# A change to a kernel

A Trainium2 kernel in raw Bass. Each change is traced through the code before it is run; then its result is given, and at the end why.

## The inputs

From the reference program:

~~~python
kernel_name = 'mk_sandwich_d1_jaxref_r4_a9de32'
_drawn_inputs = setup_inputs
def setup_inputs(seed: int=0):
    np.random.seed(seed)
    _w = jnp.asarray
    def _L0_attn_setup():
        import jax, jax.numpy as jnp
        import numpy as np
        B, S, D, H = (2, 512, 512, 16)
        HD = D // H
        SCALE = 1.0 / np.sqrt(D).astype(np.float32)
        key = jax.random.key(seed)
        k1, k2, k3 = jax.random.split(key, 3)
        x = jax.random.normal(k1, (B, S, D), dtype=jnp.float32)
        W_qkv = jax.random.normal(k2, (3 * D, D), dtype=jnp.float32) * (1.0 / np.sqrt(D))
        W_proj = jax.random.normal(k3, (D, D), dtype=jnp.float32) * (1.0 / np.sqrt(D))
        return {'x': x, 'W_qkv': W_qkv, 'W_proj': W_proj}
    _L0_attn_in = _L0_attn_setup()
    def _L0_ffn_setup():
        import jax, jax.numpy as jnp
        import numpy as np
        B, S, D = (2, 512, 512)
        MOE_D = 352
        E = 16
        K = 6
        ALPHA = 0.001
        def _moe_forward(x, gate_w, w_gate, w_up, w_down):
            b, s, d = x.shape
            T = b * s
            h = x.reshape(T, d)
            logits = h @ gate_w.T
            scores = jax.nn.softmax(logits.astype(jnp.float32), axis=-1)
            topk_w, topk_idx = jax.lax.top_k(scores, K)
            cw = jnp.zeros((T, E), jnp.float32)
            cw = cw.at[jnp.arange(T)[:, None], topk_idx].add(topk_w)
            y = jnp.zeros((T, d), x.dtype)
            for e in range(E):
                g = h @ w_gate[e].T
                u = h @ w_up[e].T
                out = jax.nn.silu(g) * u @ w_down[e].T
                y = y + cw[:, e:e + 1].astype(x.dtype) * out
            counts = jnp.sum(jax.nn.one_hot(topk_idx.reshape(b, s * K), E, dtype=jnp.float32), axis=1)
            ce = counts * (E / (s * K))
            scores_bse = scores.reshape(b, s, E)
            aux = jnp.mean(jnp.sum(ce * scores_bse.mean(axis=1), axis=1)) * ALPHA
            return (y.reshape(b, s, d), aux)
        key = jax.random.key(seed)
        ks = jax.random.split(key, 5)
        sd = 1.0 / np.sqrt(D)
        sm = 1.0 / np.sqrt(MOE_D)
        return {'x': jax.random.normal(ks[0], (B, S, D), jnp.float32), 'gate_w': jax.random.normal(ks[1], (E, D), jnp.float32) * sd, 'w_gate': jax.random.normal(ks[2], (E, MOE_D, D), jnp.float32) * sd, 'w_up': jax.random.normal(ks[3], (E, MOE_D, D), jnp.float32) * sd, 'w_down': jax.random.normal(ks[4], (E, D, MOE_D), jnp.float32) * sm}
    _L0_ffn_in = _L0_ffn_setup()
    _d = {'L0_attn_x': _L0_attn_in['x'], 'L0_attn_W_qkv': _L0_attn_in['W_qkv'], 'L0_attn_W_proj': _L0_attn_in['W_proj'], 'L0_ffn_gate_w': _L0_ffn_in['gate_w'], 'L0_ffn_w_gate': _L0_ffn_in['w_gate'], 'L0_ffn_w_up': _L0_ffn_in['w_up'], 'L0_ffn_w_down': _L0_ffn_in['w_down']}
    _x0 = _d['L0_attn_x']
    _d['L0_attn_x'] = jax.random.normal(jax.random.fold_in(jax.random.key(seed), 1), (1, 2048, 512), dtype=_x0.dtype)
    del _x0
    return _d
def setup_inputs(seed=0):
    import zlib
    import numpy as np
    out = dict(_drawn_inputs(seed))
    spreads = {}
    factors = {}
    for name, (base, spread) in spreads.items():
        noise = np.random.default_rng([zlib.crc32(name.encode()), seed]).standard_normal(out[name].shape)
        drawn = base * np.exp(spread * noise) if base else spread * noise
        out[name] = jnp.asarray(drawn.astype(out[name].dtype))
    for name, factor in factors.items():
        out[name] = (out[name] * factor).astype(out[name].dtype)
    return out
~~~

## The kernel

This version passes the check below. Parts that the changes do not touch are left out, as marked.

~~~python
from contextlib import ExitStack
import numpy as np
import concourse.bass as bass
from concourse import mybir
F32 = mybir.dt.float32
F32R = mybir.dt.float32r
ALU = mybir.AluOpType
ACT = mybir.ActivationFunctionType
AX_X = mybir.AxisListType.X
P = 128
T, D, H = 2048, 512, 16
HD = D // H
E, F, TOPK = 16, 352, 6
KC = D // P
NT = T // P
NB = 512
NTB = T // NB
# ... lines 18 to 20 left out
LOWEST = -3e38
VW = 2 * HD + 1
PIECE = 256
VPIECES = D // PIECE
QK_PIECES = 2 * D // PIECE
PIECE_UNITS = PIECE // P * NTB
# ... lines 27 to 43 left out
def f32(ap):
    return ap.bitcast(F32)
def one(ap, t):
    return ap[bass.ds(t, 1)].rearrange("a p d -> (a p) d")
def three_passes(nc, out, pairs, chunks, part=None):
    for c in part or range(chunks):
        a_hi, a_lo, b_hi, b_lo = pairs(c)
# ... lines 51 to 56 stand in the diff
        count[0] += 1
        ins.then_inc(step, 1)
        pool.wait_ge(step, count[0])
    make(nc.gpsimd.tensor_copy(ident_r[:], ident[:]))
    make(nc.gpsimd.memset(mask_f[:], 0.0))
    make(nc.gpsimd.affine_select(out=mask_f[:, 0:P], in_=mask_f[:, 0:P], compare_op=ALU.is_ge, fill=MASKED,
                                 base=0, pattern=[[-1, P]], channel_multiplier=1))
    make(nc.gpsimd.tensor_copy(mask_q[:], mask_f[:, 0:P]))
    make(nc.gpsimd.memset(mask_f[:, 0:P], 0.0))
# ... lines 66 to 72 stand in the diff
        spent = []
        def sem(n):
            spent.append(ctx.enter_context(nc.semaphore(n)))
            return spent[-1]
        w_raw = rows[:, 0:12, :].rearrange("p a b -> p (a b)").rearrange("p (k n) -> p k n", k=KC)
        x_in = rows[:, 12:16, :]
        xn = sb("xn", [P, 2, D], F32)
# ... lines 80 to 83 left out
        xt_hi, xt_lo = (multi[:, 0, i * T // 2:(i + 1) * T // 2].rearrange("p (s c q) -> p s c q", s=2, c=KC)
                        for i in range(2))
        xT_hi = sb("xT_hi", [P, KC, T], F32R)
        xT_lo = sb("xT_lo", [P, KC, T], F32R)
# ... lines 88 to 93 stand in the diff
        ident_made, ones_set, masks_step = sem("e_ident_made"), sem("e_ones_set"), sem("e_masks_step")
        x_landed = [sem(f"e_x_landed{i}") for i in range(4)]
        wv_landed, wqk_landed = [sem(f"e_wv_landed{v}") for v in range(VPIECES)], sem("e_wqk_landed")
        stats, aggr, rstd_done = sem("e_stats"), sem("e_aggr"), sem("e_rstd_done")
        veps_done = sem("e_veps_done")
        xn_ready, tp_ready = sem("e_xn_ready"), sem("e_tp_ready")
        xt_hi_done, xt_lo_done, xT_copied = sem("e_xt_hi_done"), sem("e_xt_lo_done"), [sem(f"e_xT_copied{i}") for i in range(2)]
        v_ready, v_hi_done, v_lo_done = sem("e_v_ready"), sem("e_v_hi_done"), sem("e_v_lo_done")
# ... lines 102 to 107 stand in the diff
        def qk_units(eng, unit, before=lambda n: None):
            for q in range(QK_PIECES):
# ... lines 110 to 118 stand in the diff
                                unit(i * 2 + (base + k), k, q, f, i * 2 + k)
        @block.sync
        def _(sp):
            for s in range(4):
                sp.dma_start(x_in[:, s, :], x_dram[s]).then_inc(x_landed[s], 16)
                if s < VPIECES:
                    cols = slice(2 * D + s * PIECE, 2 * D + (s + 1) * PIECE)
                    sp.dma_start(w_raw[:, :, cols], wqkv_dram[:, :, cols]).then_inc(wv_landed[s], 16)
            def tile(t, k):
                if inside(t, 4, NT):
                    sp.wait_ge(xn_ready, t + 1)
                    sp.dma_start(x_in[:, k % 4, :], one(x_dram, t + 4)).then_inc(x_landed[k % 4], 16)
                sp.wait_ge(xt_lo_done, t + 1)
                toks = bass.ds(t * P, P)
                sp.dma_start(f32(xT_hi[:, :, toks]), f32(xt_hi[:, k % 2])).then_inc(xT_copied[k % 2], 16)
                sp.dma_start(f32(xT_lo[:, :, toks]), f32(xt_lo[:, k % 2])).then_inc(xT_copied[k % 2], 16)
                if isinstance(t, int) and t == 3:
# ... lines 136 to 148 stand in the diff
                        for i, part in enumerate(parts):
                            sp.dma_start(f32(multi[i * HD:(i + 1) * HD, stack, :]), qk_dram[part, 0:HD, :]
                                         ).then_inc(head0_landed, 16)
            qk_units(sp, park, first_head)
        @block.gpsimd
        def _(pool):
            nc.gpsimd.memset(ident[:], 0.0).then_inc(ident_made, 1)
# ... lines 156 to 158 left out
            nc.gpsimd.memset(ln_consts[:, 0:1], EPS).then_inc(ident_made, 1)
            nc.gpsimd.memset(ln_consts[:, 1:2], -0.5).then_inc(ident_made, 1)
            pool.wait_ge(ident_made, 4)
            nc.gpsimd.memset(f32(v_all[:, :, :, 2 * HD:VW]), 1.0).then_inc(ones_set, 1)
            def inverse_deviation(t, k):
                pool.wait_ge(aggr, t + 1)
                if inside(t, -1, NT):
                    pool.wait_ge(rstd_done, t)
                nc.gpsimd.tensor_tensor(veps[:], mv[:, k % 2, 1:2], ln_consts[:, 0:1], ALU.add).then_inc(veps_done, 1)
                pool.wait_ge(veps_done, t + 1)
# ... lines 169 to 175 stand in the diff
                nc.gpsimd.tensor_tensor(w_lo[:, slot_of(q), chunk], raw, f32(w_hi[:, slot_of(q), chunk]),
                                        ALU.subtract).then_inc(wqk_lo_done, 1)
            wqk_hi_count = [0]
# ... lines 179 to 185 left out
            for q in range(1, QK_PIECES):
                if 1 <= q <= VPIECES:
                    pool.wait_ge(v_ready, NT)
                if q > VPIECES:
# ... lines 190 to 195 stand in the diff
                act.wait_ge(wv_landed[v], 16)
                nc.scalar.activation(w_hi[:, v], w_raw[:, :, 2 * D + v * PIECE:2 * D + (v + 1) * PIECE],
                                     ACT.Copy).then_inc(wv_hi_done, 1)
            act.wait_ge(ones_set, 1)
            def high_parts(t, k):
                if inside(t, 0, NT):
                    act.wait_ge(tp_ready, t + 1)
                    if inside(t, -2, NT):
                        act.wait_ge(xT_copied[k % 2], (t - k % 2) * 16)
                        act.wait_ge(v_ready, t - 1)
                    nc.scalar.activation(xt_hi[:, k % 2], tp[:, k % 2], ACT.Copy).then_inc(xt_hi_done, 1)
# ... lines 207 to 212 left out
            def unit_high(n, k, q, f, tb):
                act.wait_ge(unit_ready, n + 1)
                if not isinstance(n, int) or n >= 2:
                    act.wait_ge(parked[k], (n - k) * 16)
# ... lines 217 to 219 left out
        def _(dve):
# ... lines 221 to 226 left out
            def normalise(t, k):
                dve.wait_ge(rstd_done, t + 1)
                if inside(t, -2, NT):
                    dve.wait_ge(tp_ready, t - 1)
                nc.vector.tensor_scalar(xn[:, k % 2], x_in[:, k % 4, :], mv[:, k % 2, 0:1], rstd[:, k % 2, 0:1],
                                        ALU.subtract, ALU.mult).then_inc(xn_ready, 1)
            def low_parts(t, k):
# ... lines 234 to 240 left out
                if inside(t, 0, NT):
                    dve.wait_ge(xt_hi_done, t + 1)
                    nc.vector.tensor_tensor(xt_lo[:, k % 2], tp[:, k % 2], f32(xt_hi[:, k % 2]),
                                            ALU.subtract).then_inc(xt_lo_done, 1)
                if inside(t, -1, NT):
                    dve.wait_ge(v_hi_done, t)
                    v_tile = v_all[:, :, bass.ds(t - 1, 1), :].rearrange("p h a c -> p (h a) c")
                    nc.vector.tensor_tensor(v_tile[:, :, HD:2 * HD],
                                            vp[:, (k - 1) % 2, :].rearrange("p (h c) -> p h c", h=H),
                                            f32(v_tile[:, :, 0:HD]), ALU.subtract).then_inc(v_lo_done, 1)
# ... lines 251 to 255 left out
            for v in range(VPIECES):
                dve.wait_ge(wv_hi_done, v + 1)
                nc.vector.tensor_tensor(w_lo[:, v], w_raw[:, :, 2 * D + v * PIECE:2 * D + (v + 1) * PIECE],
                                        f32(w_hi[:, v]), ALU.subtract).then_inc(wv_lo_done, 1)
            stepped(dve, 4, 2, 4, NT + 1, low_parts)
            def unit_low(n, k, q, f, tb):
# ... lines 262 to 267 stand in the diff
            pe.wait_ge(ident_made, 2)
            def transpose_tile(t, k):
                pe.wait_ge(xn_ready, t + 1)
                if inside(t, -2, NT):
                    pe.wait_ge(xt_lo_done, t - 1)
                for c in range(KC):
                    last = nc.tensor.transpose(tp[:, k % 2, c, :], xn[:, k % 2, c * P:(c + 1) * P], ident[:])
                last.then_inc(tp_ready, 1)
            def values(t, k):
                if inside(t, 1, NT):
                    transpose_tile(t + 1, k + 1)
                pe.wait_ge(xt_lo_done, t + 1)
                if isinstance(t, int) and t == 0:
                    pe.wait_ge(wv_lo_done, VPIECES)
                if inside(t, -2, NT):
                    pe.wait_ge(v_lo_done, t - 1)
# ... lines 284 to 289 left out
            def unit(n, k, q, f, tb):
                if isinstance(n, int) and n == 0:
                    for slot in range(2):
                        pe.wait_ge(xT_copied[slot], 32 * NT // 2)
                pe.wait_ge(wqk_lo_done, KC + q)
                if not isinstance(n, int) or n >= 2:
                    pe.wait_ge(unit_lo_done, n - 1)
                cols, toks = slice(f * P, (f + 1) * P), bass.ds(tb * NB, NB)
# ... lines 298 to 303 stand in the diff
NS = len(S_TILES)
J_FIRST = [next(t for t, s in enumerate(S_TILES) if s[0] == j) for j in range(NTB)]
# ... lines 306 to 330 stand in the diff
def hi_dve_tiles(h):
    return HI_DVE_LAST if isinstance(h, int) and h == H - 1 else HI_DVE
def lo_pool_tiles(h):
# ... lines 334 to 346 stand in the diff
        prob = sb("prob", [P, RING, 2, NB], F32)
        prob_hi = sb("prob_hi", [P, RING, 2, NB], F32R)
        prob_lo = sb("prob_lo", [P, RING, 2, NB], F32R)
        o_sb = sb("o_sb", [VW, 2, NB], F32)
        ident_r, mask_q, mask_k = (masks[n] for n in ("ident_r", "mask_q", "mask_k"))
        part_max = sb("part_max", [P, NT, NTB], F32)
        row_max = sb("row_max", [P, NT], F32)
# ... lines 354 to 362 left out
        ones_set, maxima_cleared = sem("a_ones_set"), sem("a_maxima_cleared")
        kq_landed = [head0_landed, sem("a_kq_landed1")]
        v_landed = [sem(f"a_v_landed{p}") for p in range(2)]
        max_a_landed = [sem(f"a_max_a_landed{p}") for p in range(2)]
        max_b_landed = [sem(f"a_max_b_landed{p}") for p in range(2)]
        piece_ready, piece_done = sem("a_piece_ready"), sem("a_piece_done")
        row_max_a, row_max_b = sem("a_row_max_a"), sem("a_row_max_b")
        max_a_out, max_b_out = sem("a_max_a_out"), sem("a_max_b_out")
# ... lines 371 to 374 left out
        max_turned, out_turned, out_stored = sem("a_max_turned"), sem("a_out_turned"), sem("a_out_stored")
        out_read, out_summed, recip_done = sem("a_out_read"), sem("a_out_summed"), sem("a_recip_done")
# ... lines 377 to 383 left out
        def wait_hi(eng, h, t):
            tiles = hi_dve_tiles(h)
            if t in tiles:
                eng.wait_ge(hi_dve, h * len(HI_DVE) + (count_before(tiles, t) + 1))
            else:
                eng.wait_ge(hi_act, h * (NS - len(HI_DVE | WHOLE)) + (t - count_before(tiles | WHOLE, t) + 1))
        def wait_lo(eng, h, t):
            tiles = lo_pool_tiles(h)
            if t in tiles:
                eng.wait_ge(lo_pool, h * len(LO_POOL) + (count_before(tiles, t) + 1))
            else:
                eng.wait_ge(lo_dve, h * (NS - len(LO_POOL | WHOLE)) + (t - count_before(tiles | WHOLE, t) + 1))
        @block.sync
        def _(sp):
            def load_head(h, p):
                for dst, parts in ((ks[p], (2, 3, 2)), (qs[p], (0, 0, 1))):
                    for n, part in enumerate(parts):
                        sp.dma_start(f32(dst[n * HD:(n + 1) * HD, :]),
                                     qk_dram[part, bass.ds(h * HD, HD), :]).then_inc(kq_landed[p], 16)
# ... lines 403 to 405 left out
            def send_max_a(p):
                sp.dma_start(f32(qs[p][ROW_MAX:ROW_MAX + 1, 0:QA * P]).rearrange("a (t q) -> a t q", t=QA),
                             f32(max_rows[:, :])).then_inc(max_a_landed[p], 16)
            def send_max_b(p):
                sp.dma_start(f32(qs[p][ROW_MAX:ROW_MAX + 1, QA * P:T]).rearrange("a (t q) -> a t q", t=NT - QA),
                             f32(max_rows_b[:, :])).then_inc(max_b_landed[p], 16)
            assert [s.num for s in spent] == list(range(spent[0].num, spent[0].num + len(spent)))
            sp.sem_clear(range(spent[0].num, spent[-1].num + 1))
# ... lines 414 to 421 stand in the diff
                        sp.wait_ge(scores_ready, h * NS)
                    load_head(h + 1, 1 - p)
                    if not first:
                        sp.wait_ge(pv_done, h * NS)
                    load_v(h + 1, 1 - p)
# ... lines 427 to 442 stand in the diff
                                        ).then_inc(out_summed, 1)
                pool.wait_ge(out_summed, g + 1)
                pool.wait_ge(recip_done, g + 1)
                nc.gpsimd.tensor_tensor(rows[:, NTB * j:NTB * (j + 1), bass.ds(h * HD, HD)], o_sum[:],
                                        recip[:].to_broadcast([P, NTB, HD]), ALU.mult
                                        ).then_inc(out_stored, 1)
            def head(h, p, visit, first, last):
                for t, (j, kp, c0) in enumerate(S_TILES):
                    if t in lo_pool_tiles(h):
                        pool.wait_ge(prob_ready, h * NS + (t + 1))
                        wait_hi(pool, h, t)
                        nc.gpsimd.tensor_tensor(prob_lo[:, t % RING, :, c0:NB], prob[:, t % RING, :, c0:NB],
                                                f32(prob_hi[:, t % RING, :, c0:NB]), ALU.subtract).then_inc(lo_pool, 1)
                    what = SHARED_AT.get(t)
# ... lines 457 to 463 left out
        def _(act):
            def copy_out(g, j, done):
                act.wait_ge(pv_done, done)
                if not (isinstance(g, int) and g < 2):
                    act.wait_ge(out_turned, g - 1)
                nc.scalar.activation(o_sb[:, j % 2, :], op[0:VW, :], ACT.Copy).then_inc(out_copied, 1)
            def high_part(h, t):
                if t not in hi_dve_tiles(h) | WHOLE:
                    c0 = S_TILES[t][2]
                    act.wait_ge(prob_ready, h * NS + (t + 1))
                    nc.scalar.activation(prob_hi[:, t % RING, :, c0:NB], prob[:, t % RING, :, c0:NB],
# ... lines 475 to 490 stand in the diff
        @block.vector
        def _(dve):
            nc.vector.memset(part_max[:], LOWEST).then_inc(maxima_cleared, 1)
            dve.wait_ge(maxima_cleared, 1)
# ... lines 495 to 510 stand in the diff
                turned = shared[:, 0:NTB * FW].rearrange("p (a c) -> p a c", c=FW)
                if not (isinstance(g, int) and g == 0):
                    dve.wait_ge(out_stored, g)
                nc.vector.reciprocal(recip[:], turned[:, :, 2 * HD:VW]).then_inc(recip_done, 1)
                nc.vector.tensor_copy(o_turned[:], turned[:, :, 0:2 * HD]).then_inc(out_read, 1)
            def high_part(h, t):
                if t in hi_dve_tiles(h):
                    c0 = S_TILES[t][2]
                    dve.wait_ge(prob_ready, h * NS + (t + 1))
                    nc.vector.tensor_copy(prob_hi[:, t % RING, :, c0:NB], prob[:, t % RING, :, c0:NB]).then_inc(hi_dve, 1)
            def low_part(h, t):
                if t in lo_pool_tiles(h) | WHOLE:
                    return
                c0 = S_TILES[t][2]
# ... lines 525 to 540 stand in the diff
                    pieces = [] if last else list(range(sum(PIECES_AT[:t]), sum(PIECES_AT[:t + 1])))
                    for n in pieces[:1]:
                        piece(h + 1, n)
# ... lines 544 to 547 left out
                    for n in pieces[1:3]:
                        piece(h + 1, n)
                    if t >= 1:
                        low_part(h, t - 1)
                    elif not first:
                        low_part(h - 1, NS - 1)
# ... lines 554 to 560 stand in the diff
                    if what == NTB - 1 and not first:
                        read_out(h * NTB - 1)
                    if what in range(NTB - 1):
                        read_out(h * NTB + what)
            heads(dve, head)
            high_part(H - 1, NS - 1)
            low_part(H - 1, NS - 1)
            read_out(H * NTB - 1)
        @block.tensor
        def _(pe):
# ... lines 571 to 578 stand in the diff
                if diagonal:
                    last = nc.tensor.matmul(mp[:, n % 2, k1 - k0 - P:k1 - k0], ident_r[:], mask_q[:],
                                            start=False, stop=True)
# ... lines 582 to 588 stand in the diff
                pe.wait_ge(out_copied, g + 1)
                for q in range(NTB):
                    last = nc.tensor.transpose(shared[:, q * FW:q * FW + VW], o_sb[:, j % 2, q * P:(q + 1) * P],
                                               ident[0:VW, 0:VW])
                last.then_inc(out_turned, 1)
            def times_v(h, p, t, parts=(0, 1)):
# ... lines 595 to 597 left out
                if t in WHOLE:
                    if parts[0] == 0:
                        pe.wait_ge(prob_ready, h * NS + (t + 1))
# ... lines 601 to 607 left out
                for part in parts:
                    (wait_hi, wait_lo)[part](pe, h, t)
# ... lines 610 to 617 left out
            def scores(h, p, t):
                j, kp, c0 = S_TILES[t]
                if not (isinstance(h, int) and h == 0 and t < 2):
                    pe.wait_ge(prob_ready, h * NS + (t - 1))
                for b in range(2):
                    kb = 2 * kp + b
                    diagonal = kp >= 2 * j
                    skipped = P if diagonal and b and not (isinstance(h, int) and h == 0) else 0
                    first = c0 + skipped
                    last = nc.tensor.matmul(sp_[:, t % 2, b, first:NB], ks[p][0:ROW_MAX + 1, kb * P:(kb + 1) * P],
                                            qs[p][0:ROW_MAX + 1, j * NB + first:(j + 1) * NB], start=True, stop=not diagonal)
                    if diagonal:
                        mask = mask_k[:, :] if b and not skipped else mask_k[:, P:2 * P]
# ... lines 631 to 654 stand in the diff
                    for part, ahead in ((0, pieces[:1]), (1, pieces[1:2])):
                        for n in ahead:
                            piece(h + 1, 1 - p, n)
                        if t >= LAG:
                            times_v(h, p, t - LAG, (part,))
                        elif not first:
                            times_v(h - 1, 1 - p, NS - LAG + t, (part,))
# ... lines 662 to 680 stand in the diff
                        pe.wait_ge(out_read, h * NTB + 1)
                        turn_out(h * NTB + 1, 1)
                    if what == "max_a" and not last:
                        pe.wait_ge(out_read, h * NTB + 2)
                        turn_maxima(h + 1, "a")
                    if what == 2:
# ... lines 687 to 693 stand in the diff
                times_v(H - 1, (H - 1) % 2, t)
            pe.wait_ge(out_read, H * NTB - 1)
            turn_out(H * NTB - 1, NTB - 1)
# ... lines 697 to 706 left out
KINDS = ((4, 0, QUADS), (2, QUADS, QUADS + DOUBLES), (1, QUADS + DOUBLES, QUADS + DOUBLES + SINGLES))
# ... lines 708 to 710 left out
    order = [1] * FORCED
# ... lines 712 to 719 left out
ENTRY = [LISTED + b if b < FORCED else
# ... lines 721 to 733 left out
KIND_AT = 32
JUST_UNDER = -(1.0 - 1e-5)
BATCHES = ((0, 4), (4, 8), (8, 11), (11, 14), (14, 16))
# ... lines 737 to 748 left out
ID_RING, AHEAD = 12, 4
# ... lines 750 to 766 left out
def shared_space(ctx, nc, big, parts):
    with ExitStack() as inner:
        small = [inner.enter_context(nc.sbuf_tensor(*part)) for part in parts]
    return small, [ctx.enter_context(nc.sbuf_tensor(*one)) for one in big]
def stage_route_experts(nc, x_dram, wproj_landed, w_dram, h_dram, acc_dram, list_dram, chosen_dram, out_dram, rows, flat, ident, ln_consts):
    with ExitStack() as ctx:
        sb = lambda n, s, d: ctx.enter_context(nc.sbuf_tensor(n, s, d))
        pb = lambda n, s: ctx.enter_context(nc.psum_tensor(n, s, F32))
        sem = lambda n: ctx.enter_context(nc.semaphore(n))
# ... lines 776 to 872 left out
        def table_entry(table, b):
            at = next(KIND_AT * k + ENTRY[b] - lo for k, (n, lo, hi) in enumerate(KINDS) if lo <= ENTRY[b] < hi)
# ... lines 875 to 893 left out
        def _(sp):
# ... lines 895 to 947 left out
            for b in range(FORCED, BLOCKS):
                if b + AHEAD < BLOCKS:
                    done = b + AHEAD - ID_RING
# ... lines 951 to 969 left out
        def _(pool):
# ... lines 971 to 1065 left out
            for q in range(NT // 2):
                lo, hi = 2 * q, 2 * q + 2
                if q < 4:
                    dst = flat[:, lo * D:hi * D].rearrange("p (n d) -> p n d", n=2)
                elif q < 7:
                    dst = late[:, lo - 8:hi - 8, :]
# ... lines 1072 to 1086 left out
        def _(act):
# ... lines 1088 to 1229 left out
        def _(dve):
# ... lines 1231 to 1247 left out
            def route_first(b):
                lo, hi = BATCHES[b]
                n, tiles = hi - lo, slice(lo, hi)
# ... lines 1251 to 1259 left out
            def route_rest(b):
                lo, hi = BATCHES[b]
                n, tiles = hi - lo, slice(lo, hi)
# ... lines 1263 to 1289 left out
            def code_batch(b):
                lo, hi = BATCHES[b]
                n, tiles = hi - lo, slice(lo, hi)
# ... lines 1293 to 1461 left out
            for q in range(NT // 4):
# ... lines 1463 to 1465 left out
                for t in range(4 * q, 4 * q + 4):
                    dve.wait_ge(centred, t + 1)
                    nc.vector.scalar_tensor_tensor(rows[:, t, :], final_tile(t), rstd[:, t, 0:1], rows[:, t, :],
                                                   ALU.mult, ALU.add).then_inc(out_ready, 1)
        @block.tensor
        def _(pe):
# ... lines 1472 to 1495 left out
            def router_logits(s):
# ... lines 1497 to 1500 left out
                at = (s - BATCHES[b][0]) * P
# ... lines 1502 to 1529 left out
            def list_tokens(s):
                pe.wait_ge(lane_done, TOPK * (s + 1))
                if s in EDGES_POOL:
                    pe.wait_ge(edge_pool, TOPK * (EDGES_POOL.index(s) + 1))
                else:
                    pe.wait_ge(edge_act, EDGE_ITEMS.index((s, TOPK - 1)) + 1)
# ... lines 1536 to 1637 left out
def build_layer(nc, x, wqkv, wproj, wgate, wexp, out):
    qk_dram = nc.dram_tensor("qk_parts", [4, D, T], F32, kind="Internal").ap()
# ... lines 1640 to 1643 left out
    x_tiles = x.rearrange("(n p) d -> n p d", p=P)
    out_tiles = out.rearrange("(n p) d -> n p d", p=P)
    with ExitStack() as ctx:
        rows = ctx.enter_context(nc.sbuf_tensor("rows", [P, NT, D], F32))
        ident = ctx.enter_context(nc.sbuf_tensor("ident", [P, P], F32))
        ln_consts = ctx.enter_context(nc.sbuf_tensor("ln_consts", [P, 2], F32))
        with nc.sbuf_tensor("multi", [P, 2, T], F32R) as multi:
# ... lines 1651 to 1656 stand in the diff
            masks = {n: early.enter_context(nc.sbuf_tensor(n, shape, dtype)) for n, shape, dtype in (
                ("ident_r", [P, P], F32R),
                ("mask_q", [P, P], F32R),
# ... lines 1660 to 1668 stand in the diff
    import concourse.bacc as bacc
    from concourse.bass_utils import run_bass_kernel_spmd
# ... lines 1671 to 1691 left out
~~~

## The check

Each version is built for the chip and then run in the instruction-level simulator with its race detector on. The run must end, and the outputs must be finite and agree with the reference within bounds. A version can fail by a data race, a semaphore race, a deadlock, NaN or inf, wrong values, a read of memory that it has not written, or a refusal by the build. The simulator fills memory that was never written with NaN and refuses most reads of bytes that still belong to an earlier tile.

## Change 1, to the kernel above

~~~diff
--- before.py
+++ after.py
@@ -51,6 +51,28 @@
         for n, (a, b) in enumerate(((a_hi, b_hi), (a_hi, b_lo), (a_lo, b_hi))):
             last = nc.tensor.matmul(out, a, b, start=c == n == 0, stop=c == chunks - 1 and n == 2)
     return last
+PIECES = [(qb, kb) for qb in range(NT) for kb in range(qb // 4 + 1)]
+NPC = len(PIECES)
+QA = 12
+NPC_A = sum(1 for qb, _ in PIECES if qb < QA)
+K_ROWS, ROW_MAX = 3 * HD, 3 * HD
+KQ_LOADS = 6
+QK_ORDER = (2, 0, 3, 1)
+MASK_STEPS = 7
+HEAD0_FROM = 19
+HEAD0_UNITS = 11
+def head0_pieces(n):
+    i = n - HEAD0_FROM
+    if not 0 <= i < HEAD0_UNITS:
+        return range(0)
+    return range(i * NPC // HEAD0_UNITS, (i + 1) * NPC // HEAD0_UNITS)
+def piece_keys(n):
+    qb, kb = PIECES[n]
+    return qb, kb, kb * NB, min((kb + 1) * NB, (qb + 1) * P)
+def head0_ready(part):
+    return (NPC_A if part == "a" else NPC) - 1
+def head0_turned_at(n):
+    return [part for part in "ab" if head0_ready(part) in head0_pieces(n - 1)]
 def attention_constants(nc, pool, step, ident, ident_r, mask_q, mask_k, mask_f):
     count = [0]
     def make(ins):
@@ -66,7 +88,7 @@
     make(nc.gpsimd.affine_select(out=mask_f[:], in_=mask_f[:], compare_op=ALU.is_ge, fill=MASKED,
                                  base=-P, pattern=[[1, 2 * P]], channel_multiplier=-1))
     make(nc.gpsimd.tensor_copy(mask_k[:], mask_f[:]))
-def stage_embed_qkv(nc, x_dram, wqkv_dram, rows, v_all, ident, ln_consts, qk_dram, multi, head0_landed, parked, masks):
+def stage_embed_qkv(nc, x_dram, wqkv_dram, rows, v_all, ident, ln_consts, qk_dram, multi, head0_landed, head0_max_landed, parked, masks):
     with ExitStack() as ctx:
         sb = lambda n, s, d: ctx.enter_context(nc.sbuf_tensor(n, s, d))
         pb = lambda n, s: ctx.enter_context(nc.psum_tensor(n, s, F32))
@@ -88,6 +110,9 @@
         w_hi = sb("e_w_hi", [P, 3, KC, PIECE], F32R)
         w_lo = sb("e_w_lo", [P, 3, KC, PIECE], F32R)
         qk_hi, qk_lo = x_in[:, 0:2, :].bitcast(F32R), x_in[:, 2:4, :].bitcast(F32R)
+        part_max = xn[:, 1, 0:NT * NTB].rearrange("p (t k) -> p t k", t=NT)
+        row_max = xn[:, 1, NT * NTB:NT * NTB + NT]
+        max_a, max_b = (xn[0:n, 1, at:at + P].bitcast(F32R) for n, at in ((QA, P), (NT - QA, 2 * P)))
         tp = pb("e_tp", [P, 2, KC, P])
         vp = pb("e_vp", [P, 2, NB])
         qp = pb("e_qp", [P, 2, NB])
@@ -102,6 +127,9 @@
         wv_hi_done, wv_lo_done = sem("e_wv_hi_done"), sem("e_wv_lo_done")
         wqk_hi_done, wqk_lo_done = sem("e_wqk_hi_done"), sem("e_wqk_lo_done")
         unit_ready, unit_hi_done, unit_lo_done = sem("e_unit_ready"), sem("e_unit_hi"), sem("e_unit_lo")
+        maxima_cleared, piece_ready, piece_done = sem("e_maxima_cleared"), sem("e_piece_ready"), sem("e_piece_done")
+        head0_ones = sem("e_head0_ones")
+        row_max_done, max_turned, max_out = sem("e_row_max_done"), sem("e_max_turned"), sem("e_max_out")
         block = ctx.enter_context(nc.Block())
         def slot_of(q):
             return (VPIECES + q) % 3
@@ -110,9 +138,9 @@
                 for f in range(PIECE // P):
                     base = (q * (PIECE // P) + f) * NTB
                     before(base)
-                    if base == 0:
-                        for n in range(NTB):
-                            unit(n, n % 2, q, f, n)
+                    if base == 0 or base >= QK_PIECES // 2 * PIECE_UNITS:
+                        for tb in range(NTB):
+                            unit(base + tb, tb % 2, q, f, tb)
                     else:
                         with eng.Fori(0, NTB // 2) as i:
                             for k in range(2):
@@ -136,13 +164,21 @@
                     sp.dma_start(w_raw[:, :, 0:2 * D], wqkv_dram[:, :, 0:2 * D]).then_inc(wqk_landed, 16)
             stepped(sp, 4, 2, 4, NT, tile)
             def park(n, k, q, f, tb):
-                which, row = 1 - q // 2, (q % 2) * PIECE + f * P
+                which, row = QK_ORDER[q] // 2, (QK_ORDER[q] % 2) * PIECE + f * P
                 sp.wait_ge(unit_lo_done, n + 1)
                 for part, src in enumerate((qk_hi, qk_lo)):
                     sp.dma_start(qk_dram[2 * which + part, row:row + P, bass.ds(tb * NB, NB)],
                                  f32(src[:, k, :])).then_inc(parked[k], 16)
+                if isinstance(n, int):
+                    for part in head0_turned_at(n - 1):
+                        send_maxima(part)
+            def send_maxima(part):
+                src, lo, hi = (max_a, 0, QA) if part == "a" else (max_b, QA, NT)
+                sp.wait_ge(max_out, 1 if part == "a" else 2)
+                sp.dma_start(f32(multi[ROW_MAX:ROW_MAX + 1, 1, lo * P:hi * P]).rearrange("a (t q) -> a t q", t=hi - lo),
+                             f32(src)).then_inc(head0_max_landed, 16)
             def first_head(n):
-                for at, stack, parts in ((PIECE_UNITS, 0, (2, 3, 2)), (3 * PIECE_UNITS, 1, (0, 0, 1))):
+                for at, stack, parts in ((PIECE_UNITS, 0, (2, 3, 2)), (2 * PIECE_UNITS, 1, (0, 0, 1))):
                     if n == at:
                         for k in range(2):
                             sp.wait_ge(parked[k], 16 * n)
@@ -169,7 +205,7 @@
                 nc.gpsimd.tensor_tensor(rstd[:, k % 2], veps[:], ln_consts[:, 1:2], ALU.pow).then_inc(rstd_done, 1)
             def split(q, chunk):
                 done = wqk_hi_count[0] = wqk_hi_count[0] + 1
-                src = (q + QK_PIECES // 2) % QK_PIECES
+                src = QK_ORDER[q]
                 raw = w_raw[:, chunk, src * PIECE:(src + 1) * PIECE]
                 nc.gpsimd.tensor_copy(w_hi[:, slot_of(q), chunk], raw).then_inc(wqk_hi_done, 1)
                 pool.wait_ge(wqk_hi_done, done)
@@ -190,6 +226,9 @@
                     pool.wait_ge(unit_ready, (q - 2) * PIECE_UNITS)
                 split(q, slice(0, KC))
             attention_constants(nc, pool, masks_step, ident, mask_f=xn[:, 0, 0:2 * P], **masks)
+            for slot in range(2):
+                pool.wait_ge(xT_copied[slot], 32 * NT // 2)
+            nc.gpsimd.memset(f32(multi[ROW_MAX:ROW_MAX + 1, 0, :]), 1.0).then_inc(head0_ones, 1)
         @block.scalar
         def _(act):
             for v in range(VPIECES):
@@ -262,6 +301,30 @@
                 dve.wait_ge(unit_hi_done, n + 1)
                 nc.vector.tensor_tensor(qk_lo[:, k, :], qp[:, k, :], f32(qk_hi[:, k, :]),
                                         ALU.subtract).then_inc(unit_lo_done, 1)
+                if not isinstance(n, int):
+                    return
+                for part in head0_turned_at(n):
+                    maxima_out(part)
+                for i in head0_pieces(n):
+                    piece(i)
+                    for part in "ab":
+                        if i == head0_ready(part):
+                            row_maxima(part)
+            def piece(i):
+                qb, kb, k0, k1 = piece_keys(i)
+                dve.wait_ge(piece_ready, i + 1)
+                nc.vector.reduce_max(part_max[:, qb, kb:kb + 1], vp[:, i % 2, 0:k1 - k0], AX_X).then_inc(piece_done, 1)
+            def row_maxima(part):
+                tiles = slice(0, QA) if part == "a" else slice(QA, NT)
+                dve.wait_ge(piece_done, head0_ready(part) + 1)
+                nc.vector.tensor_reduce(row_max[:, tiles], part_max[:, tiles, :], AX_X, ALU.max).then_inc(row_max_done, 1)
+            def maxima_out(part):
+                dst, n = (max_a, QA) if part == "a" else (max_b, NT - QA)
+                dve.wait_ge(max_turned, 1 if part == "a" else 2)
+                nc.vector.tensor_scalar(dst, tp[0:n, 0, 0, :], -1.0, None, ALU.mult).then_inc(max_out, 1)
+            dve.wait_ge(tp_ready, NT)
+            nc.vector.memset(part_max, LOWEST).then_inc(maxima_cleared, 1)
+            dve.wait_ge(maxima_cleared, 1)
             qk_units(dve, unit_low)
         @block.tensor
         def _(pe):
@@ -298,6 +361,35 @@
                 three_passes(nc, qp[:, k, :],
                              lambda c: (w_hi[:, slot_of(q), c, cols], w_lo[:, slot_of(q), c, cols],
                                         xT_hi[:, c, toks], xT_lo[:, c, toks]), KC).then_inc(unit_ready, 1)
+                if not isinstance(n, int):
+                    return
+                for part in head0_turned_at(n):
+                    turn_maxima(part)
+                for i in head0_pieces(n):
+                    piece(i)
+            def piece(i):
+                qb, kb, k0, k1 = piece_keys(i)
+                if i == 0:
+                    pe.wait_ge(head0_landed, 16 * KQ_LOADS)
+                    pe.wait_ge(v_lo_done, NT)
+                    pe.wait_ge(masks_step, MASK_STEPS)
+                if i >= 2:
+                    pe.wait_ge(piece_done, i - 1)
+                diagonal = k1 == (qb + 1) * P
+                last = nc.tensor.matmul(vp[:, i % 2, 0:k1 - k0], multi[0:K_ROWS, 1, qb * P:(qb + 1) * P],
+                                        multi[0:K_ROWS, 0, k0:k1], start=True, stop=not diagonal)
+                if diagonal:
+                    last = nc.tensor.matmul(vp[:, i % 2, k1 - k0 - P:k1 - k0], masks["ident_r"][:], masks["mask_q"][:],
+                                            start=False, stop=True)
+                last.then_inc(piece_ready, 1)
+            def turn_maxima(part):
+                lo, hi = (0, QA) if part == "a" else (QA, NT)
+                pe.wait_ge(row_max_done, 1 if part == "a" else 2)
+                if part == "a":
+                    pe.wait_ge(xt_lo_done, NT)
+                else:
+                    pe.wait_ge(max_out, 1)
+                nc.tensor.transpose(tp[0:hi - lo, 0, 0, :], row_max[:, lo:hi], ident[:]).then_inc(max_turned, 1)
             qk_units(pe, unit)
     return spent
 S_TILES = [(j, kp, 2 * P * max(0, kp - 2 * j)) for j in range(NTB) for kp in range(2 * j + 2)]
@@ -306,25 +398,14 @@
 J_LAST = [max(t for t, s in enumerate(S_TILES) if s[0] == j) for j in range(NTB)]
 LAG = 4
 RING = 5
-PIECES = [(qb, kb) for qb in range(NT) for kb in range(qb // 4 + 1)]
-NPC = len(PIECES)
-QA = 12
-NPC_A = sum(1 for qb, _ in PIECES if qb < QA)
 PIECES_AT = (0, 0, 0, 0, 0, 3, 4, 3, 4, 2, 1, 2, 1, 3, 3, 3, 3, 3, 3, 2)
 PIECES_AT_A = next(t for t in range(NS) if sum(PIECES_AT[:t]) >= NPC_A)
 assert sum(PIECES_AT) == NPC and NS == len(PIECES_AT) and NS % RING == 0
 SHARED_AT = {3: "max_b", 6: 3, 9: 0, 15: 1, 16: "max_a", 18: 2}
-KQ_LOADS = 6
 FW = VW + 1
 WHOLE = {7, 17, 18}
 HI_DVE, HI_DVE_LAST = {2, 3, 9}, {1, 2, 3, 4, 5, 8, 9, 11, 13, 15, 19}
 LO_POOL, LO_POOL_LAST = set(range(NS)) - {0, 1, 10} - WHOLE, {0, 4, 8, 10, 11, 12, 16}
-FIRST_AT = (0, 1, 2)
-def first_pieces(t):
-    if t not in FIRST_AT:
-        return range(0)
-    i, left = FIRST_AT.index(t), NPC - NPC_A
-    return range(NPC_A + i * left // len(FIRST_AT), NPC_A + (i + 1) * left // len(FIRST_AT))
 def load_projection(sp, flat, wproj_dram, wgate_dram, landed):
     for src, at, n in ((wproj_dram, 0, KC * D), (wgate_dram, KC * D, KC * E)):
         sp.dma_start(flat[:, at:at + n].rearrange("p (k n) -> p k n", k=KC), src).then_inc(landed, 16)
@@ -334,13 +415,12 @@
     return LO_POOL_LAST if isinstance(h, int) and h == H - 1 else LO_POOL
 def count_before(which, t):
     return sum(1 for s in which if s < t)
-def stage_attention(nc, rows, v_all, ident, qk_dram, multi, head0_landed, parked, masks, flat, wproj_dram, wgate_dram,
+def stage_attention(nc, rows, v_all, ident, qk_dram, multi, head0_landed, head0_max_landed, parked, masks, flat, wproj_dram, wgate_dram,
                     wproj_landed, spent):
     with ExitStack() as ctx:
         sb = lambda n, s, d: ctx.enter_context(nc.sbuf_tensor(n, s, d))
         pb = lambda n, s: ctx.enter_context(nc.psum_tensor(n, s, F32))
         sem = lambda n: ctx.enter_context(nc.semaphore(n))
-        K_ROWS, ROW_MAX = 3 * HD, 3 * HD
         ks = [multi[:, 0, :], sb("k_stack1", [P, T], F32R)]
         qs = [multi[:, 1, :], sb("q_stack1", [P, T], F32R)]
         vs = [sb(f"v_head{p}", [P, NT, VW], F32R) for p in range(2)]
@@ -414,8 +494,7 @@
             load_v(0, 0)
             for k in range(2):
                 sp.wait_ge(parked[k], 16 * QK_PIECES * PIECE_UNITS)
-            sp.wait_ge(max_a_out, 1)
-            send_max_a(0)
+            sp.wait_ge(head0_max_landed, 32)
             def head(h, p, visit, first, last):
                 if not last:
                     if not first:
@@ -427,16 +506,17 @@
                 if last:
                     sp.wait_ge(scores_ready, h * NS)
                     load_projection(sp, flat, wproj_dram, wgate_dram, wproj_landed)
-                sp.wait_ge(max_b_out, h + 1)
-                send_max_b(p)
+                if not first:
+                    sp.wait_ge(max_b_out, h)
+                    send_max_b(p)
                 if not last:
-                    sp.wait_ge(max_a_out, h + 2)
+                    sp.wait_ge(max_a_out, h + 1)
                     send_max_a(1 - p)
             heads(sp, head)
         @block.gpsimd
         def _(pool):
-            for p in range(2):
-                nc.gpsimd.memset(f32(ks[p][ROW_MAX:ROW_MAX + 1, :]), 1.0).then_inc(ones_set, 1)
+            nc.gpsimd.memset(f32(ks[1][ROW_MAX:ROW_MAX + 1, :]), 1.0).then_inc(ones_set, 1)
+            pool.wait_ge(ones_set, 1)
             def store_out(h, g, j):
                 pool.wait_ge(out_read, g + 1)
                 nc.gpsimd.tensor_tensor(o_sum[:], o_turned[:, :, 0:HD], o_turned[:, :, HD:2 * HD], ALU.add
@@ -475,16 +555,16 @@
                                          ACT.Copy).then_inc(hi_act, 1)
             def head(h, p, visit, first, last):
                 for t, (j, kp, c0) in enumerate(S_TILES):
+                    if t == J_LAST[-1] + LAG - NS and not first:
+                        copy_out(h * NTB - 1, NTB - 1, h * NS)
+                    for jj in range(NTB - 1):
+                        if t == J_LAST[jj] + LAG:
+                            copy_out(h * NTB + jj, jj, h * NS + (J_LAST[jj] + 1))
                     act.wait_ge(scores_ready, h * NS + (t + 1))
                     if not (first and t < RING):
                         act.wait_ge(pv_done, h * NS + (t + 1 - RING))
                     nc.scalar.activation(prob[:, t % RING, :, c0:NB], sp_[:, t % 2, :, c0:NB], ACT.Exp,
                                          scale=SCALE).then_inc(prob_ready, 1)
-                    if t == J_LAST[-1] + LAG - NS and not first:
-                        copy_out(h * NTB - 1, NTB - 1, h * NS)
-                    for jj in range(NTB - 1):
-                        if t == J_LAST[jj] + LAG:
-                            copy_out(h * NTB + jj, jj, h * NS + (J_LAST[jj] + 1))
                     high_part(h, t)
             heads(act, head)
             copy_out(H * NTB - 1, NTB - 1, H * NS)
@@ -495,16 +575,16 @@
             def piece(h, n):
                 qb, kb = PIECES[n]
                 width = min(NB, (qb + 1) * P - kb * NB)
-                dve.wait_ge(piece_ready, h * NPC + (n + 1))
+                dve.wait_ge(piece_ready, (h - 1) * NPC + (n + 1))
                 nc.vector.reduce_max(part_max[:, qb, kb:kb + 1], mp[:, n % 2, 0:width], AX_X).then_inc(piece_done, 1)
             def row_maxima(h, part):
                 tiles, count, done = ((slice(0, QA), NPC_A, row_max_a) if part == "a" else
                                       (slice(QA, NT), NPC, row_max_b))
-                dve.wait_ge(piece_done, h * NPC + count)
+                dve.wait_ge(piece_done, (h - 1) * NPC + count)
                 nc.vector.tensor_reduce(row_max[:, tiles], part_max[:, tiles, :], AX_X, ALU.max).then_inc(done, 1)
             def maxima_out(h, part):
                 dst, done = (max_rows, max_a_out) if part == "a" else (max_rows_b, max_b_out)
-                dve.wait_ge(max_turned, h * 2 + (1 if part == "a" else 2))
+                dve.wait_ge(max_turned, (h - 1) * 2 + (1 if part == "a" else 2))
                 nc.vector.tensor_scalar(dst[:, :], shared[0:dst.shape[0], 0:P], -1.0, None, ALU.mult).then_inc(done, 1)
             def read_out(g):
                 dve.wait_ge(out_turned, g + 1)
@@ -525,16 +605,9 @@
                 wait_hi(dve, h, t)
                 nc.vector.tensor_tensor(prob_lo[:, t % RING, :, c0:NB], prob[:, t % RING, :, c0:NB],
                                         f32(prob_hi[:, t % RING, :, c0:NB]), ALU.subtract).then_inc(lo_dve, 1)
-            for n in range(NPC_A):
-                piece(0, n)
-            row_maxima(0, "a")
-            maxima_out(0, "a")
             def head(h, p, visit, first, last):
                 for t, (j, kp, c0) in enumerate(S_TILES):
-                    if first:
-                        for n in first_pieces(t):
-                            piece(0, n)
-                    if t == (FIRST_AT[-1] + 1 if first else 0):
+                    if t == 0 and not first:
                         row_maxima(h, "b")
                     if t == PIECES_AT_A and not last:
                         row_maxima(h + 1, "a")
@@ -554,7 +627,7 @@
                     for n in pieces[3:]:
                         piece(h + 1, n)
                     what = SHARED_AT.get(t)
-                    if what == "max_b":
+                    if what == "max_b" and not first:
                         maxima_out(h, "b")
                     if what == "max_a" and not last:
                         maxima_out(h + 1, "a")
@@ -571,8 +644,8 @@
             def piece(h, p, n):
                 qb, kb = PIECES[n]
                 k0, k1 = kb * NB, min((kb + 1) * NB, (qb + 1) * P)
-                if not (isinstance(h, int) and h == 0 and n < 2):
-                    pe.wait_ge(piece_done, h * NPC + (n - 1))
+                if not (isinstance(h, int) and h == 1 and n < 2):
+                    pe.wait_ge(piece_done, (h - 1) * NPC + (n - 1))
                 diagonal = k1 == (qb + 1) * P
                 last = nc.tensor.matmul(mp[:, n % 2, 0:k1 - k0], qs[p][0:K_ROWS, qb * P:(qb + 1) * P],
                                         ks[p][0:K_ROWS, k0:k1], start=True, stop=not diagonal)
@@ -582,7 +655,7 @@
                 last.then_inc(piece_ready, 1)
             def turn_maxima(h, part):
                 tiles, done = (slice(0, QA), row_max_a) if part == "a" else (slice(QA, NT), row_max_b)
-                pe.wait_ge(done, h + 1)
+                pe.wait_ge(done, h)
                 nc.tensor.transpose(shared[0:tiles.stop - tiles.start, 0:P], row_max[:, tiles], ident[:]
                                     ).then_inc(max_turned, 1)
             def turn_out(g, j):
@@ -631,24 +704,20 @@
                         last = nc.tensor.matmul(sp_[:, t % 2, b, first:first + mask.shape[1]], ident_r[:], mask,
                                                 start=False, stop=True)
                 last.then_inc(scores_ready, 1)
-            pe.wait_ge(kq_landed[0], 16 * KQ_LOADS)
-            for n in range(NPC_A):
-                piece(0, 0, n)
-            turn_maxima(0, "a")
             def head(h, p, visit, first, last):
                 for t, (j, kp, c0) in enumerate(S_TILES):
-                    if t == J_FIRST[NTB - 1]:
-                        pe.wait_ge(max_b_landed[p], visit * 16 + 16)
+                    if t == J_FIRST[NTB - 1] and not first:
+                        pe.wait_ge(max_b_landed[p], (visit + p) * 16)
                     pieces = [] if last else list(range(sum(PIECES_AT[:t]), sum(PIECES_AT[:t + 1])))
                     if t == LAG:
                         pe.wait_ge(v_landed[p], visit * 16 + 16)
-                    if first:
-                        for n in first_pieces(t):
-                            piece(0, 0, n)
+                    if first and t == NS - 1:
+                        pe.wait_ge(ones_set, 1)
                     if t == 0:
                         if first:
-                            pe.wait_ge(ones_set, 2)
-                        pe.wait_ge(max_a_landed[p], visit * 16 + 16)
+                            pe.wait_ge(head0_max_landed, 32)
+                        else:
+                            pe.wait_ge(max_a_landed[p], (visit + p) * 16)
                     scores(h, p, t)
                     if pieces and pieces[0] == 0:
                         pe.wait_ge(kq_landed[1 - p], (visit + p) * (16 * KQ_LOADS) + 16 * KQ_LOADS)
@@ -662,19 +731,14 @@
                     for n in pieces[2:]:
                         piece(h + 1, 1 - p, n)
                     what = SHARED_AT.get(t)
-                    if what == "max_b":
-                        if first:
-                            pe.wait_ge(max_a_out, 1)
-                        else:
-                            pe.wait_ge(out_read, h * NTB - 1)
+                    if what == "max_b" and not first:
+                        pe.wait_ge(out_read, h * NTB - 1)
                         turn_maxima(h, "b")
                     if what == NTB - 1 and not first:
-                        pe.wait_ge(max_b_out, h + 1)
+                        pe.wait_ge(max_b_out, h)
                         turn_out(h * NTB - 1, NTB - 1)
                     if what == 0:
-                        if first:
-                            pe.wait_ge(max_b_out, 1)
-                        else:
+                        if not first:
                             pe.wait_ge(out_read, h * NTB)
                         turn_out(h * NTB, 0)
                     if what == 1:
@@ -687,7 +751,7 @@
                         if last:
                             pe.wait_ge(out_read, h * NTB + 2)
                         else:
-                            pe.wait_ge(max_a_out, h + 2)
+                            pe.wait_ge(max_a_out, h + 1)
                         turn_out(h * NTB + 2, 2)
             heads(pe, head)
             for t in range(NS - LAG, NS):
@@ -1651,6 +1715,7 @@
             pass
         flat = ctx.enter_context(nc.sbuf_tensor("multi_raw", [P, 2 * T], F32))
         head0_landed = ctx.enter_context(nc.semaphore("head0_landed"))
+        head0_max_landed = ctx.enter_context(nc.semaphore("head0_max_landed"))
         wproj_landed = ctx.enter_context(nc.semaphore("wproj_landed"))
         with ExitStack() as early:
             v_all = early.enter_context(nc.sbuf_tensor("v_all", [P, H, NT, VW], F32R))
@@ -1660,9 +1725,9 @@
                 ("mask_k", [P, 2 * P], F32R),
                 )}
             parked = [early.enter_context(nc.semaphore(f"qk_parked{i}")) for i in range(2)]
-            spent = stage_embed_qkv(nc, x_tiles, wqkv, rows, v_all, ident, ln_consts, qk_dram, multi, head0_landed, parked,
+            spent = stage_embed_qkv(nc, x_tiles, wqkv, rows, v_all, ident, ln_consts, qk_dram, multi, head0_landed, head0_max_landed, parked,
                                     masks)
-            stage_attention(nc, rows, v_all, ident, qk_dram, multi, head0_landed, parked, masks, flat, wproj, wgate,
+            stage_attention(nc, rows, v_all, ident, qk_dram, multi, head0_landed, head0_max_landed, parked, masks, flat, wproj, wgate,
                             wproj_landed, spent)
         stage_route_experts(nc, x_tiles, wproj_landed, wexp, h_dram, acc_dram, list_dram, chosen_dram, out_tiles, rows, flat, ident, ln_consts)
 def kernel(L0_attn_x, L0_attn_W_qkv, L0_attn_W_proj, L0_ffn_gate_w, L0_ffn_w_gate, L0_ffn_w_up, L0_ffn_w_down):
~~~

### Trace

1. The diff, in order.
 - `PIECES`, `QA`, `K_ROWS`, `ROW_MAX` and `KQ_LOADS` move to the top; `QK_ORDER`, `MASK_STEPS` and the head-0 helpers are new.
 - Embed stage: views of `xn[:,1]`, seven semaphores, integer units from base 16, a new piece order, park and head-0 loads, the sends of the maxima, the ones row of `multi`, and head-0 pieces on DVE and PE using `vp` and `tp`.
 - Attention: the head-0 pieces are removed, counters shift by one head, and ACT's `copy_out` moves ahead of the exp.
 - `build_layer`: `head0_max_landed` is added.

2. Constants. `NPC` = 4+8+12+16 = 40 and `NPC_A` = 24. `PIECE_UNITS` = 8, so there are 32 units. `head0_pieces`: 19 gives 0..2, 20 gives 3..6, 24 gives 18..20, 25 gives 21..24, 29 gives 36..39. Piece 23 falls at n=25, so part a turns at 26 and is sent at 27. Piece 39 falls at 29, so b turns at 30 and is sent at 31. `base >= 16` makes n an integer from 16 to 31, which covers all of these. `base + tb` has the parity of `tb`, so slot k is right.

3. Piece order. `split` takes source 2,0,3,1; `park` puts q=0 in K row 0, q=1 in Q row 0, q=2 in K row 256, q=3 in Q row 256. These agree. Head 0 needs rows 0:32. K is loaded before unit 8 with `parked[k]` at 128 (4 units × 2 × 16), Q before unit 16 at 256. Only that many DMAs have been issued, so both thresholds mean everything landed.

4. Could the K load overwrite `xt_hi`/`xt_lo` in `multi[:,0]`? Unit 0 on PE waits `xT_copied[slot]` for 256, and the parked waits follow from units. Closed. The ones row at partition 96: Pool waits both `xT_copied` at 256, and earlier `pool.wait_ge(v_ready, NT)` covers PE's value reads. The K load touches partitions 0..95 only.

5. `xn` sharing. `part_max` is elements 0..63 of slot 1, `row_max` 64..79, `max_a` 128..255, `max_b` 256..383, and `mask_f` is slot 0. The last readers of slot 1 are transposes; `dve.wait_ge(tp_ready, NT)` precedes the memset, and `maxima_cleared` precedes the reductions. Views cover every entry that the row reduction reads, because the memset fills all 64.

6. PE `piece(0)` waits head0_landed 96, `v_lo_done` 16 and `masks_step` 7. The `make` calls are: ident copy, memset, select, mask_q, memset, select, mask_k, which is 7. Could Pool be too late? Its last split waits `unit_ready` 8, long passed at n=19. `vp` is free after `v_lo_done` 16. Piece i waits `piece_done` i-1, so piece i-2's read of the same bank is over. The two matmuls of a diagonal piece form one group in their own bank, apart from `qp`.

7. Deadlock across units? At n=19 PE issues unit 19, pieces 0, 1, then piece 2 waiting for `piece_done` 1. DVE finishes `unit_low(19)`, whose inputs are already issued, then piece 0. At 25 DVE does piece 23, the row maxima (`piece_done` 24), then piece 24. PE at 26 issues its unit, then waits `row_max_done` 1. DVE at 26 subtracts, then waits `max_turned` 1. SP at 27 parks, then waits `max_out` 1. At 30 the b turn waits `row_max_done` 2 and `max_out` 1. No wait points forward. `tp` bank 0 is free by `xt_lo_done` 16, then by `max_out` 1.

8. Operands: the transpose gives 12 or 4 partitions by 128 columns in PSUM, and DVE reads a single PSUM tensor and writes SBUF from partition 0. The DMA from `xn` to row 96 has the old shapes.

9. The max_b send may still be in flight when the embed stage frees `xn`. Who writes there next? `xn` is the first SBUF tensor of its stage and `k_stack1` the first of the next, so by stack allocation the latter covers it. Pool's early memset hits partition 96 only; the DMA reads partitions 0..3 (a: 0..11). `load_head(1, 1)` into partitions 0..95 comes after SP's `wait_ge(head0_max_landed, 32)`. `load_v(0, 0)` comes earlier but goes to `v_head0`, behind both 8 KiB stacks. The two sends share a semaphore, but 32 is their total.

10. `head0_ones` has no waiter. PE reads `multi[96, 0]` in the next block and SP's `sem_clear` takes that semaphore. Ordering rests on the block boundary, whose code is not printed. The stage's other memory hand-overs and the clear itself also cross that boundary; only here does a sole Pool instruction have no completion wait. If the boundary drains the engines this is ordered. It remains a risk, not a shown fault.

11. Attention counters. Pieces start for head 1 with `(h-1)*40`; its pieces 0 and 1 need no wait as `mp` is unused. `row_max_a`/`_b`: turning head 1 needs 1 each, the first increments. `max_turned` thresholds run 1 (a, head 0 step 16), 2 (b, head 1 step 3), 3. SP: `max_a_out` h+1 and `max_b_out` h. Landed waits `(visit + p) * 16`, taking visit as h//2: head 1 gives 16 on slot 1, head 2 gives 16 on slot 0, head 3 gives 32 on slot 1, each the number of sends so far. `max_rows` reuse: head 2's a comes after PE's wait for head 1's a at t=0, and b likewise at t=12.

12. Removed waits. Head 0's `kq_landed` wait is now at piece 0 in the embed stage. `ones_set` 2 becomes 1 at t=19, before head 1 reads `ks[1]`. Head 0's `max_b_out`/`max_a_out` waits guarded `shared`; its first use is now `turn_out(0)` at t=9, after which `out_read` guards it, or `max_a_out`/`max_b_out` where the use before was a turn of the maxima. `scores` of head 0 waits 32 before row 96 is read. Later `kq_landed[0]` waits of 192 still count 96 from the embed stage.

13. Does the moved `copy_out` deadlock? `J_LAST` = 1, 5, 11, 19, so copies fall at t = 5, 9, 15 and 3. At 5 ACT waits for `times_v(1)`, which PE issues in step 5 after `scores(5)`, which needs only exp 3. High and low parts of tile 1 follow from exp 1. At 9, `out_turned` must count head h-1's last turn, done at step 6. At 15 it needs the turn of step 9, whose copy was at 5. At 3 it needs the turn of step 15. None needs the exp now behind the copy. Some DVE lines of these steps are left out; the tail after `heads` fits high parts lagging by one tile.

14. Semaphores: eight more exist, seven inside the contiguous `spent` range; stage 3's demand is not printed. SBUF does not grow.

15. Weighing: no printed line gives a certain fault. The riskiest new access is the in-flight max_b DMA read of freed `xn`, closed by `sp.wait_ge(head0_max_landed, 32)` before the load of `k_stack1`. Next is the unwaited `head0_ones` at the block boundary. The forecast is a pass.

Verdict before the run: it passes the check (chance of passing: 82 in 100).

### Result

The version passed the check. It also gave the right result on a Trainium2 chip.

## Why change 1 passed

A near version failed with a data race:

~~~text
RaceCondition: Single-core race (core 0)
WRITE(k_stack1) without proper synchronization with prior op READ(xn) that updates head0_max_landed to 32, but this WRITE only waited on head0_max_landed >= 0. Both are SDMA packets (numbered per (queue, engine) ring, over the whole run, in the order their producers registered them): prior is packets on HWDGE queue of SP (qSPDynamicHW) engines 0,1,2,3 (#122 on engine 0); current is packets on HWDGE queue of SP (qSPDynamicHW) engines 0,1,2,3,4,5,6,7,8,9,10,11,12,13,14,15 (#124 on engine 0): the two DMAs spray these bytes over their engines differently (or the simulator does not know which engin [cut]
[cut]
~~~

From that version to this one:

~~~diff
--- before.py
+++ after.py
@@ -495,4 +495,5 @@
             for k in range(2):
                 sp.wait_ge(parked[k], 16 * QK_PIECES * PIECE_UNITS)
+            sp.wait_ge(head0_max_landed, 32)
             def head(h, p, visit, first, last):
                 if not last:
@@ -516,4 +517,5 @@
         def _(pool):
             nc.gpsimd.memset(f32(ks[1][ROW_MAX:ROW_MAX + 1, :]), 1.0).then_inc(ones_set, 1)
+            pool.wait_ge(ones_set, 1)
             def store_out(h, g, j):
                 pool.wait_ge(out_read, g + 1)
~~~

The place most easily broken is the hand-over of `xn`. The embed stage sends head 0's negated maxima by DMA straight out of views of `xn` (`max_a`, `max_b`). The next stage reuses those SBUF bytes: the near version's message names a WRITE of `k_stack1` against the READ of `xn` "that updates head0_max_landed to 32", and says the write waited only for `>= 0`.

Both DMAs are on SP's queue. Issue order there is no completion order, as the Trainium skill's DMA page states, and the message adds that the two DMAs spray these bytes over their engines differently: such a dependent DMA must be held behind the first one's completion. The passing version has `sp.wait_ge(head0_max_landed, 32)` after the parked waits and before `heads(sp, head)`, whose `load_head(h + 1, 1 - p)` writes `k_stack1`. The semaphore is raised by the two sends only, 16 each, so 32 is their full total and both reads are over.

The near version also lacked `pool.wait_ge(ones_set, 1)` after the ones memset. The visible message does not concern that line. What it alone prevents is not run separately. PE has its own `pe.wait_ge(ones_set, 1)` at `t == NS - 1`, before head 1 reads that row.

The trace in hindsight. The forecast was right. Step 9 decided it: it found the overlap of `xn` with `k_stack1` and the line `sp.wait_ge(head0_max_landed, 32)`, and the near version's message confirms both. One is broader than its evidence. Step 10 says "only here does a sole Pool instruction have no completion wait", which the printed code cannot show, because parts of both stages are left out. The true printed fact is only that `head0_ones` has no printed wait. The pass leaves no reported race there; what the block boundary does is not printed. Step 13 rested on left-out DVE and PE lines, step 11 on taking visit as h//2, and step 9's layout on assumed stack allocation, which the message supports.

To carry over. When a change makes a DMA read a stage's scratch buffer near the stage's end, check that the queue that next overwrites those bytes waits for that DMA's full completion count, even if it is the same queue, when the two DMAs spray these bytes over their engines differently.
